# A change to a kernel

A Trainium2 kernel in Tile for eight cores. Each change is traced through the code before it is run; then its result is given, and at the end why.

## The inputs

From the reference program:

~~~python
kernel_name = 'mk_prb_d1_jaxref_r2_63489b'
~~~

The reference program's inputs, by name, type and shape, before any split over the cores:

~~~text
L0_attn_x: bfloat16 [8, 1024, 512]
L0_attn_W_in: bfloat16 [512, 2048]
L0_attn_conv_w: bfloat16 [1024, 1, 4]
L0_attn_conv_b: bfloat16 [1024]
L0_attn_W_x: bfloat16 [1024, 33]
L0_attn_A_log: bfloat16 [1024, 16]
L0_attn_D_param: bfloat16 [1024]
L0_attn_dt_bias: bfloat16 [1024]
L0_attn_W_out: bfloat16 [1024, 512]
L0_ffn_w_gate: bfloat16 [1408, 512]
L0_ffn_w_up: bfloat16 [1408, 512]
L0_ffn_w_down: bfloat16 [512, 1408]
~~~

## The kernel

This version passes the check below.

~~~python
import bisect
import numpy as np
import concourse.bass as bass
from concourse import mybir
from concourse.libnrt import (
    PhysicalAddress,
    get_dma_mask_from_physical,
    logical_to_physical_core_id,
)
dt = mybir.dt
BF, F32, I32, U16 = dt.bfloat16, dt.float32, dt.int32, dt.uint16
AF = mybir.ActivationFunctionType
ALU = mybir.AluOpType
AX = mybir.AxisListType
GROUPS = [list(range(8))]
CORES = ("core_a", "core_b", "hbm")
MAGIC = 1.5 * 2.0**22
TIE = 1.0 - 2.0**-21
def input_shard_spec():
    return {
        "L0_attn_x": (CORES, None, None),
        "L0_ffn_w_gate": (CORES, None),
        "L0_ffn_w_up": (CORES, None),
        "L0_ffn_w_down": (CORES, None),
    }
def kernel(tc, ins, outs):
    nc = tc.nc
    out = outs[0]
    T, DM, DI, NS, NI = 1024, 512, 1024, 16, 1408
    KD = DI // 128
    KM = DM // 128
    TT = T // 128
    CH = 512
    CHUNKS = [(0, 512), (512, 384), (896, 128)]
    SG = 4
    JB = 88
    x_d = ins["L0_attn_x"]
    cD = nc.dram_tensor("c_rows", [NS, T], BF)
    zD = nc.dram_tensor("z_rows", [128, KD, T], BF)
    xcD = nc.dram_tensor("xc_rows", [128, KD, T], BF)
    ident_d = nc.inline_tensor(np.eye(128, dtype=np.float32), name="ident_f32")
    v, act, pool_e, pe, sp = nc.vector, nc.scalar, nc.gpsimd, nc.tensor, nc.sync
    with (
        tc.sbuf_pool(name="const", bufs=1) as cp,
        tc.psum_pool(name="ps", bufs=1) as pp,
    ):
        def bank(tag, dtype=F32, shape=None):
            bufs = {"g": 3, "bu": 3, "y": 2}[tag]
            if shape is None:
                shape = [128, 512] if dtype == F32 else [128, 1024]
            return pp.tile(shape, dtype, tag=tag, bufs=bufs, name="ps_" + tag)
        rot = [0]
        def anybank(dtype=F32, shape=None):
            rot[0] += 1
            return bank(["bu", "y", "bu", "y", "bu"][rot[0] % 5], dtype, shape)
        ident = cp.tile([128, 128], BF, name="ident")
        pool_e.dma_start(out=ident[:], in_=ident_d[:])
        ident32 = cp.tile([128, 128], F32, name="ident32")
        alog = cp.tile([128, KD * NS], BF, name="alog")
        act.dma_start(out=alog[:], in_=ins["L0_attn_A_log"].rearrange("(p k) s -> p (k s)", k=KD))
        Aneg = cp.tile([128, KD * NS], F32, name="Aneg")
        cb_b = cp.tile([128, KD], BF, name="cb_b")
        cbias = cp.tile([128, KD], F32, name="cbias")
        dp_b = cp.tile([128, KD], BF, name="dp_b")
        db_b = cp.tile([128, KD], BF, name="db_b")
        dbias = cp.tile([128, KD], F32, name="dbias")
        cw_b = cp.tile([128, KD, 4], BF, name="cw_b")
        wx = cp.tile([128, KD, 33], BF, name="wx")
        diagD = cp.tile([128, KD, 128], BF, name="diagD")
        state = cp.tile([128, KD * NS], BF, name="state")
        xqT = cp.tile([128, KM, T], BF, name="xqT")
        dtt = cp.tile([128, KD, T], BF, name="dtt")
        uT = cp.tile([128, TT, DI], BF, name="uT")
        uTv = uT[:].rearrange("p t (k q) -> p t k q", k=KD)
        Bt = cp.tile([128, TT, NS], BF, name="Bt")
        identr = cp.tile([128, 128, SG], BF, name="identr")
        pool_e.tensor_copy(identr[:], ident[:].unsqueeze(2).to_broadcast([128, 128, SG]))
        mine = cp.tile([128, 2112], BF, name="mine", tag="mine")
        dBs = {}
        def diag_b(ci, g, t):
            if t == 0:
                dBs[ci, g] = cp.tile([128, CH // 128, 128, SG], BF, name="dB", bufs=NS // SG)
            b = Bt[:, CHUNKS[ci][0] // 128 + t, g * SG : g * SG + SG]
            v.tensor_tensor(dBs[ci, g][:, t], identr[:], b.unsqueeze(1).to_broadcast([128, 128, SG]), ALU.mult)
        def load_c(c0, n, g):
            b = cp.tile([128, SG, CH], BF, name="cB", bufs=NS // SG)
            sp.dma_start(out=b[:, :, 0:n], in_=cD[g * SG : g * SG + SG, c0 : c0 + n].partition_broadcast(128))
            return b
        front_pool = tc.sbuf_pool(name="front", bufs=1, side="right")
        fp = front_pool.__enter__()
        if True:
            early_pool = tc.sbuf_pool(name="early", bufs=1)
            ep = early_pool.__enter__()
            xin = ep.tile([128, TT, DM], BF, name="xin")
            def load_x(h):
                sp.dma_start(
                    out=xin[:, 2 * h : 2 * h + 2, :],
                    in_=x_d[0, 256 * h : 256 * h + 256, :].rearrange("(a p) f -> p a f", p=128),
                )
            load_x(0)
            load_x(1)
            win_d = ins["L0_attn_W_in"].rearrange("(k p) n -> p k n", p=128)
            winx = fp.tile([128, KM, DI], BF, name="win")
            winz = fp.tile([128, KM, DI], BF, name="winz")
            sp.dma_start(out=winx[:], in_=win_d[:, :, 0:DI])
            sp.dma_start(out=cw_b[:], in_=ins["L0_attn_conv_w"].rearrange("(p k) o c -> p k (o c)", k=KD))
            sp.dma_start(out=cb_b[:], in_=ins["L0_attn_conv_b"].rearrange("(p k) -> p k", k=KD))
            sp.dma_start(out=db_b[:], in_=ins["L0_attn_dt_bias"].rearrange("(p k) -> p k", k=KD))
            sp.dma_start(out=dp_b[:], in_=ins["L0_attn_D_param"].rearrange("(p k) -> p k", k=KD))
            sp.dma_start(out=wx[:], in_=ins["L0_attn_W_x"].rearrange("(p k) s -> p k s", k=KD))
            load_x(2)
            load_x(3)
            sp.dma_start(out=ident32[:], in_=ident_d[:])
            wgu = ep.tile([88, 4, DM], BF, name="wgu")
            sp.dma_start(out=wgu[:, 0:2, :], in_=ins["L0_ffn_w_gate"].rearrange("(e p) f -> p e f", p=88))
            sp.dma_start(out=wgu[:, 2:4, :], in_=ins["L0_ffn_w_up"].rearrange("(e p) f -> p e f", p=88))
            wd = ep.tile([64, NI], BF, name="wd")
            sp.dma_start(out=wd[:], in_=ins["L0_ffn_w_down"][:, :])
            sp.dma_start(out=winz[:], in_=win_d[:, :, DI:])
            plan = []
            later = []
            TS = 46.5
            def ev(t, fn, *args):
                if t >= TS:
                    later.append((int((t - TS) / 1.25), fn, args))
                else:
                    plan.append((t, len(plan), fn, args))
            E = lambda slot: TS + 1.25 * slot + 0.1
            def sl(slot, fn, *args):
                later.append((slot, fn, args))
            xnT = fp.tile([128, KM, T], BF, name="xnT")
            stats = fp.tile([128, TT, 6], F32, name="stats")
            mv = fp.tile([128, TT, 2], F32, name="mv")
            rstd = fp.tile([128, TT], F32, name="rstd")
            nmr = fp.tile([128, TT], F32, name="nmr")
            eps = fp.tile([128, 1], F32, name="eps")
            halo = fp.tile([128, KD, 4], BF, name="halo")
            xcs = {}
            wxv = winx[:].rearrange("p m (q k) -> p m k q", k=KD)
            S = {}
            def ln_stats(t):
                v.bn_stats(stats[:, t, :], xin[:, t, :])
                v.bn_aggr(mv[:, t, :], stats[:, t, :])
            def ln_sqrt(hs):
                act.activation(rstd[:, hs], mv[:, hs, 1], AF.Sqrt, bias=eps[:])
            def ln_rec(hs):
                v.reciprocal(rstd[:, hs], rstd[:, hs])
                v.scalar_tensor_tensor(nmr[:, hs], mv[:, hs, 0], -1.0, rstd[:, hs], ALU.mult, ALU.mult)
            def ln_norm(t):
                xnb = S["xnb", t] = ep.tile([128, DM], BF, name="xnb", bufs=2)
                v.tensor_scalar(xnb[:], xin[:, t, :], rstd[:, t : t + 1], nmr[:, t : t + 1], ALU.mult, ALU.add)
            def ln_tr(t):
                tp = S["lt", t] = bank("g", BF, [128, KM, 128])
                for k in range(KM):
                    pe.transpose(tp[:, k, :], S["xnb", t][:, 128 * k : 128 * k + 128], ident[:])
                del S["xnb", t]
            def ln_ev(t):
                act.copy(xnT[:, :, 128 * t : 128 * t + 128], S.pop(("lt", t))[:])
            ev(0, v.memset, eps[:], 1e-5)
            for h in range(4):
                b = 11 + 1.5 * h + (3 if h > 1 else 0)
                hs = slice(2 * h, 2 * h + 2)
                for i in range(2):
                    ev(b + 0.7 * i, ln_stats, 2 * h + i)
                ev(b + 1.6, ln_sqrt, hs)
                ev(b + 2.1, ln_rec, hs)
                for i in range(2):
                    ev(b + 2.3 + 0.2 * i, ln_norm, 2 * h + i)
                    ev(b + 2.6 + 0.4 * i, ln_tr, 2 * h + i)
                    ev(b + 3.2 + 0.4 * i, ln_ev, 2 * h + i)
            def small():
                v.tensor_copy(cbias[:], cb_b[:])
                v.tensor_copy(dbias[:], db_b[:])
            def conv_w(k):
                cwd = S["cwd", k] = ep.tile([128, 4, 128], BF, name="cwd", bufs=8)
                pool_e.tensor_tensor(
                    cwd[:],
                    ident[:].unsqueeze(1).to_broadcast([128, 4, 128]),
                    cw_b[:, k].unsqueeze(2).to_broadcast([128, 4, 128]),
                    ALU.mult,
                )
            def xb_mm(k, c):
                if k == 0:
                    xcs[c] = fp.tile([128, KD, 512], BF, name="xc", bufs=1)
                ps = S["xb", k, c] = anybank() if c == 0 else bank("g")
                for m in range(KM):
                    pe.matmul(ps[:], wxv[:, m, k, :], xnT[:, m, 512 * c : 512 * c + 512], start=(m == 0), stop=(m == KM - 1))
            def xb_ev(k, c):
                xbp = S["xbp", k, c] = ep.tile([128, 516], BF, name="xbp", bufs=2)
                if c:
                    pool_e.tensor_copy(xbp[:, 0:4], halo[:, k, :])
                else:
                    pool_e.memset(xbp[:, 0:4], 0.0)
                act.copy(xbp[:, 4:516], S.pop(("xb", k, c))[:])
                if c == 0:
                    pool_e.tensor_copy(halo[:, k, :], xbp[:, 512:516])
            def xb_conv(k, c):
                ps2 = S["cv", k, c] = anybank() if c == 0 else bank("g")
                xbp, cwd = S.pop(("xbp", k, c)), S["cwd", k]
                for j in range(4):
                    pe.matmul(ps2[:], cwd[:, j, :], xbp[:, 1 + j : 513 + j], start=(j == 0), stop=(j == 3))
                if c:
                    del S["cwd", k]
            def xb_silu(k, c):
                act.activation(xcs[c][:, k, :], S.pop(("cv", k, c))[:], AF.Identity if c else AF.Silu, bias=cbias[:, k : k + 1])
            def xb_silu1(h):
                act.activation(xcs[1][:, 4 * h : 4 * h + 4, :], xcs[1][:, 4 * h : 4 * h + 4, :], AF.Silu)
            ev(16.0, small)
            X0, XK = 18.5, 2.4
            for k in range(KD):
                b = X0 + XK * k
                ev(13 + k, conv_w, k)
                ev(b, xb_mm, k, 0)
                ev(b + 1.2, xb_ev, k, 0)
                ev(b + 4.5, xb_conv, k, 0)
                ev(b + 5.7, xb_silu, k, 0)
                sl(11 + 2 * k, xb_mm, k, 1)
                sl(12 + 2 * k, xb_ev, k, 1)
                sl(14 + 2 * k, xb_conv, k, 1)
                sl(15 + 2 * k, xb_silu, k, 1)
            for h in range(2):
                sl(30, xb_silu1, h)
            def q_tiles(key, nb, P, tg, nbuf):
                S[key] = (
                    ep.tile([128, 32], F32, name=tg + "q_s", bufs=2)[0:P, 0:nb],
                    ep.tile([128, 32], F32, name=tg + "q_r", bufs=2)[0:P, 0:nb],
                    ep.tile([128, 512], F32, name=tg + "q_v", bufs=nbuf)[0:P, 0 : nb * 16],
                    ep.tile([128, 512], F32, name=tg + "q_m", bufs=nbuf)[0:P, 0 : nb * 16],
                )
            t3 = lambda a: a.rearrange("p (b j) -> p b j", j=16)
            over = lambda a: a.unsqueeze(2).to_broadcast([a.shape[0], a.shape[1], 16])
            def q_scale(key, src, i):
                scale, rinv, va, ma = S[key]
                if i == 0:
                    v.tensor_reduce(scale, t3(src()), axis=AX.X, op=ALU.max, apply_absolute_value=True)
                elif i == 1:
                    v.tensor_scalar(scale, scale, 1.0 / 6.0, 1e-12, ALU.mult, ALU.max)
                elif i == 2:
                    v.reciprocal(rinv, scale)
                else:
                    v.tensor_scalar(rinv, rinv, TIE, None, ALU.mult)
            def q_div(key, src, eng):
                scale, rinv, va, ma = S[key]
                eng.tensor_tensor(t3(va), t3(src()), over(rinv), ALU.mult)
            def q_magic(key, i):
                scale, rinv, va, ma = S[key]
                if i == 0:
                    v.tensor_scalar(ma.bitcast(I32), va.bitcast(I32), 0x7F800000, None, ALU.bitwise_and)
                else:
                    v.tensor_scalar(ma, ma, 1.0, MAGIC, ALU.max, ALU.mult)
            def q_round(key, dst, eng, i):
                scale, rinv, va, ma = S[key]
                if i < 2:
                    eng.tensor_tensor(va, va, ma, (ALU.add, ALU.subtract)[i])
                else:
                    eng.tensor_tensor(dst(), t3(va), over(scale), ALU.mult)
                    del S[key]
            def quant_steps(key, src, dst, eng):
                steps = [(q_scale, key, src, i) for i in range(4)] + [(q_div, key, src, eng)]
                return steps + [(q_magic, key, i) for i in range(2)] + [(q_round, key, dst, eng, i) for i in range(3)]
            mgu = mine[:, 0:1408].rearrange("p (k m j b) -> p k m j b", k=KM, m=2, j=16)
            wdq = ep.tile([64, 16, JB], BF, name="wdq")
            def wq(i):
                src = wgu[:, i, :] if i < 4 else wd[:, 512 * (i - 4) : min(512 * (i - 3), NI)]
                P, nb = (88, 32) if i < 4 else (64, min(32, JB - 32 * (i - 4)))
                if i < 4:
                    S["wgq", i] = ep.tile([88, DM], BF, name="wgq", bufs=2)
                    dst = t3(S["wgq", i][:])
                else:
                    dst = wdq[:, :, 32 * (i - 4) : 32 * (i - 4) + nb].rearrange("p j b -> p b j")
                key = ("wq", i)
                b, st = WQ[i]
                ev(b, q_tiles, key, nb, P, "w", 1)
                for j, f in enumerate(quant_steps(key, lambda: src, lambda: dst, v)):
                    ev(b + st * j, *f)
            def wq_tr(m):
                tp = S["wt", m] = bank("g", BF, [128, KM, 2, 88])
                for k in range(KM):
                    for e in range(2):
                        pe.transpose(tp[:, k, e, :], S["wgq", 2 * m + e][:, 128 * k : 128 * k + 128], ident[0:88, 0:88])
            def wq_ev(m):
                tp = S.pop(("wt", m))
                for k in range(KM):
                    v.tensor_copy(
                        mgu[:, k, m].rearrange("p j b -> p b j"),
                        tp[:, k].rearrange("p e q -> p (e q)").rearrange("p (b j) -> p b j", j=16),
                    )
            def wd_tr():
                tp = S["wdt"] = bank("g", BF, [128, 11, 64])
                wdqf = wdq[:].rearrange("p j b -> p (j b)")
                for q in range(11):
                    pe.transpose(tp[:, q, :], wdqf[:, 128 * q : 128 * q + 128], ident[0:64, 0:64])
            def wd_ev():
                v.tensor_copy(mine[:, 1408:2112].rearrange("p (q n) -> p q n", n=64), S.pop("wdt")[:])
            WQ = [(20.5, 0.7), (27.7, 0.75), (35.4, 0.75)] + [(E(1 + 10 * i), 1.25) for i in range(4)]
            for i in range(7):
                wq(i)
            for m in range(2):
                ev(WQ[2 * m + 1][0] + 10 * WQ[2 * m + 1][1], wq_tr, m)
                ev(WQ[2 * m + 1][0] + 10 * WQ[2 * m + 1][1] + 2, wq_ev, m)
            sl(42, wd_tr)
            sl(44, wd_ev)
            def xq_in(t):
                xnf = S["xnf", t] = ep.tile([128, DM], F32, name="xnf", bufs=2)
                act.activation(xnf[:], xin[:, t, :], AF.Identity, scale=rstd[:, t : t + 1], bias=nmr[:, t : t + 1])
                q_tiles(("xq", t), 32, 128, "x", 1)
                S["xqd", t] = ep.tile([128, DM], BF, name="xq", bufs=2)
            def xq_tr(t):
                tp = S["xt", t] = bank("g", BF, [128, KM, 128])
                for k in range(KM):
                    pe.transpose(tp[:, k, :], S["xqd", t][:, 128 * k : 128 * k + 128], ident[:])
                del S["xqd", t]
            def xq_ev(t):
                act.copy(xqT[:, :, 128 * t : 128 * t + 128], S.pop(("xt", t))[:])
            def xq(t, b, lead, st, mg, late):
                ev(b - lead, xq_in, t)
                pos = [b + st * o for o in (1, 2, 3, 4, 4.2, mg, mg + 1, mg + 1.1, mg + 1.2, mg + 1.3)]
                steps = quant_steps(("xq", t), lambda: S["xnf", t][:], lambda: t3(S["xqd", t][:]), pool_e)
                for p, f in zip(pos, steps):
                    ev(p, *f)
                ev(b + late, xq_tr, t)
                ev(b + late + 2.5, xq_ev, t)
            for t in range(TT):
                if t < 3:
                    xq(t, 28.0 + 6.5 * t, 5.0, 0.75, 10.0, 14.0)
                else:
                    xq(t, E((0, 7, 14, 20, 26)[t - 3] + 1), 2.5, 1.25, 8.5, 18.5)
            def wx_dt(c, k):
                if k == 0:
                    S["dt", c] = bank("g")
                pe.matmul(S["dt", c][:], wx[:, k, 32:33].to_broadcast([128, 128]), xcs[c][:, k, :], start=(k == 0), stop=(k == KD - 1))
            def wx_b(c):
                psb = S["b", c] = bank("bu" if c == 0 else "g")
                for t in range(4):
                    for k in range(KD):
                        pe.matmul(psb[:, NS * t : NS * t + NS], xcs[c][:, k, 128 * t : 128 * t + 128], wx[:, k, 0:NS], start=(k == 0), stop=(k == KD - 1))
            def wx_bev(c):
                act.copy(Bt[:, 4 * c : 4 * c + 4, :], S.pop(("b", c))[:, 0 : 4 * NS].rearrange("p (t s) -> p t s", s=NS))
            def wx_c(c):
                psc = S["c", c] = bank("bu" if c == 0 else "g")
                for k in range(KD):
                    pe.matmul(psc[0:NS, :], wx[:, k, NS : 2 * NS], xcs[c][:, k, :], start=(k == 0), stop=(k == KD - 1))
            def wx_cev(c):
                crow = fp.tile([128, 512], BF, name="u", bufs=2)[0:NS, :]
                act.copy(crow, S.pop(("c", c))[0:NS, :])
                sp.dma_start(out=cD[:, 512 * c : 512 * c + 512], in_=crow)
            WX = X0 + XK * KD + 5.0
            for k in range(KD):
                ev(X0 + XK * k + (8.6 if k < KD - 1 else 6.5), wx_dt, 0, k)
            ev(WX + 0.3, wx_b, 0)
            ev(WX + 1.0, wx_bev, 0)
            ev(WX + 1.1, wx_c, 0)
            sl(0, wx_cev, 0)
            sl(50, wx_b, 1)
            sl(52, wx_bev, 1)
            sl(52, wx_c, 1)
            sl(54, wx_cev, 1)
            for k in range(KD):
                sl(56, wx_dt, 1, k)
            wz = lambda m, k: winz[:].rearrange("p m (q k) -> p m k q", k=KD)[:, m, k, :]
            def z_mm(k, c):
                ps = S["z", k] = bank("g")
                for m in range(KM):
                    pe.matmul(ps[:], wz(m, k), xnT[:, m, 512 * c : 512 * c + 512], start=(m == 0), stop=(m == KM - 1))
            def z_ev(k, c):
                if k == 0:
                    S["zs", c] = fp.tile([128, KD, 512], BF, name="zs", bufs=1)
                act.copy(S["zs", c][:, k, :], S.pop(("z", k))[:])
            def z_silu(h, c):
                hs = slice(4 * h, 4 * h + 4)
                act.activation(S["zs", c][:, hs, :], S["zs", c][:, hs, :], AF.Silu)
                sp.dma_start(out=zD[:, hs, 512 * c : 512 * c + 512], in_=S["zs", c][:, hs, :])
            for c, s0, st in ((0, 0, 8), (1, 35, 12)):
                for k in range(KD):
                    sl(s0 + st * k // 8, z_mm, k, c)
                    sl(s0 + st * k // 8 + 2, z_ev, k, c)
                for h in range(2):
                    sl(s0 + st + 2, z_silu, h, c)
            def sp_xc(c):
                sp.dma_start(out=xcD[:, :, 512 * c : 512 * c + 512], in_=xcs[c][:])
            def soft(c, k):
                act.activation(dtt[:, k, 512 * c : 512 * c + 512], S["dt", c][:], AF.Softplus, bias=dbias[:, k : k + 1])
            def u_mul(c, k):
                u = S["u", c, k] = fp.tile([128, 512], BF, name="u", bufs=2)
                v.tensor_tensor(u[:], dtt[:, k, 512 * c : 512 * c + 512], xcs[c][:, k, :], ALU.mult)
            def u_tr(c, k):
                u = S.pop(("u", c, k))
                tp = S["ut", c, k] = bank("g", BF, [128, 4, 128])
                for t in range(4):
                    pe.transpose(tp[:, t, :], u[:, 128 * t : 128 * t + 128], ident[:])
            def u_ev(c, k):
                v.tensor_copy(uTv[:, c * 4 : c * 4 + 4, k, :], S.pop(("ut", c, k))[:])
            SB = WX + 0.5
            for k in range(KD):
                plan.append((SB + 0.6 * k, len(plan), soft, (0, k)))
                if k == 0:
                    for o, f in ((0.9, u_mul), (1.6, u_tr), (2.4, u_ev)):
                        plan.append((SB + o, len(plan), f, (0, k)))
                else:
                    for o, f in ((0, u_mul), (0, u_tr), (1, u_ev)):
                        sl(k + o, f, 0, k)
                sl(59, soft, 1, k)
                for o, f in ((0, u_mul), (0, u_tr), (1, u_ev)):
                    sl(63 + k // 2 + o, f, 1, k)
            sl(0, sp_xc, 0)
            sl(67, sp_xc, 1)
            def a_exp():
                act.activation(Aneg[:], alog[:], AF.Exp)
            def a_neg():
                v.tensor_scalar(Aneg[:], Aneg[:], -1.0, None, ALU.mult)
            S["warm"] = fp.tile([128, 1], F32, name="warm")
            def silu_table():
                act.activation(S["warm"][:], eps[:], AF.Silu)
            ev(10, a_exp)
            ev(17, a_neg)
            ev(20.3, silu_table)
            def diag_d():
                pool_e.tensor_tensor(
                    diagD[:],
                    ident[:].unsqueeze(1).to_broadcast([128, KD, 128]),
                    dp_b[:].unsqueeze(2).to_broadcast([128, KD, 128]),
                    ALU.mult,
                )
            ev(23, diag_d)
            for g in range(NS // SG):
                for t in range(4):
                    plan.append((WX + 2.5 + g + 0.1 * t, len(plan), diag_b, (0, g, t)))
            ET = mybir.EngineType
            with tc.manual_schedule(engines={ET.PE, ET.Activation, ET.DVE, ET.Pool}):
                for _, _, fn, args in sorted(plan, key=lambda e: e[:2]):
                    fn(*args)
            pools = [None, None]
            NG = NS // SG
            slots = [(ci, k, g, si) for ci in range(len(CHUNKS)) for k in range(KD) for g in range(NG) for si in range(SG)]
            PER = KD * NS
            SLOT_US = {512: 1.5, 384: 0.9, 256: 0.6, 128: 0.34}
            stime = [0.0]
            for ci, _, _, _ in slots:
                stime.append(stime[-1] + SLOT_US[CHUNKS[ci][1]])
            events = {}
            def at(slot, fn):
                events.setdefault(max(slot, 0), []).append(fn)
            def at_us(t, fn):
                at(min(bisect.bisect_left(stime, t), len(slots) + 40), fn)
            cBs, dAs, bus, hhs, yps, xts, zts, ygs, obs = {}, {}, {}, {}, {}, {}, {}, {}, {}
            ffn_t = {}
            def ctx(ci):
                c0, n = CHUNKS[ci]
                return c0, n, slice(c0, c0 + n), n // 128, c0 // 128
            LAST = len(CHUNKS) - 1
            wst = cp.tile([128, KD * NS], BF, name="wst")
            dt0 = cp.tile([128, KD], F32, name="dt0")
            def carry(k):
                ks = slice(k * NS, k * NS + NS)
                if k == 0:
                    act.copy(dt0[:], dtt[:, :, CHUNKS[LAST][0]])
                act.activation(wst[:, ks], Aneg[:, ks], AF.Exp, scale=dt0[:, k : k + 1])
                pool_e.tensor_tensor(wst[:, ks], wst[:, ks], state[:, ks], ALU.mult)
            dA4 = []
            def do_exp(j):
                ci, k, g, si = slots[j]
                c0, n, cs, nt, T0 = ctx(ci)
                col = k * NS + g * SG + si
                if ci == LAST:
                    G = (j - LAST * PER) // SG
                    if si == 0 and G < 5:
                        dA4.append(cp.tile([128, CH], BF, name="dA", bufs=LEXP + 1))
                        v.memset(dA4[G][:].rearrange("p (s t) -> p s t", s=SG)[:, :, 0], 0.0)
                    act.activation(
                        dA4[G % 5][:, 128 * si + 1 : 128 * si + 128], dtt[:, k, c0 + 1 : c0 + n], AF.Exp,
                        scale=Aneg[:, col : col + 1],
                    )
                    return
                x = int(ci > 0)
                dA = cp.tile([128, CH], BF, name="dA", bufs=LEXP + 1)
                act.activation(dA[:, 0 : n + x], dtt[:, k, c0 - x : c0 + n], AF.Exp, scale=Aneg[:, col : col + 1])
                dAs[j] = dA
            def lbu(j):
                return LBU + 2 if slots[j][0] == LAST else LBU
            def do_bu(j):
                ci, k, g, si = slots[j]
                c0, n, cs, nt, T0 = ctx(ci)
                if ci == LAST and si:
                    return
                bu = bank("bu")
                bus[j] = bu
                col = k * NS + g * SG + si
                if ci == LAST:
                    bu4 = bu[:].rearrange("p (s t) -> p s t", s=SG)
                    dB = dBs[ci, g][:, 0].rearrange("p q s -> p s q")
                    pe.matmul(bu4[:, :, 0], uTv[:, T0, k, :], dB[:, :, 0], start=True, stop=False)
                    pe.matmul(bu4[:, :, 0], ident[:], wst[:, col : col + SG], start=False, stop=True)
                    pe.matmul(bu4[:, :, 1:], uTv[:, T0, k, :], dB[:, :, 1:], start=True, stop=True)
                    return
                x = int(ci > 0)
                if x:
                    pe.matmul(bu[:, 0:1], ident[:], state[:, col : col + 1], start=True, stop=True)
                for t in range(nt):
                    pe.matmul(bu[:, x + 128 * t : x + 128 * t + 128], uTv[:, T0 + t, k, :], dBs[ci, g][:, t, :, si], start=True, stop=True)
            def do_scan(j):
                ci, k, g, si = slots[j]
                c0, n, cs, nt, T0 = ctx(ci)
                x = int(0 < ci < LAST)
                G = j // SG
                if si == 0 and ci < LAST:
                    hhs[G] = cp.tile([128, SG, CH], BF, name="hh", bufs=4)
                elif si == 0 and G % 2 == 0:
                    hhs[G] = hhs[G + 1] = mp.tile([128, 2, CH], BF, name="hhL", tag="hv", bufs=2)
                if ci < LAST:
                    v.tensor_tensor_scan(
                        hhs[j // SG][:, si, 0 : n + x], dAs.pop(j)[:, 0 : n + x], bus.pop(j)[:, 0 : n + x],
                        0.0, ALU.mult, ALU.add,
                    )
                elif si == SG - 1:
                    dA = dA4[(j - LAST * PER) // SG % 5]
                    v.tensor_tensor_scan(hhs[G][:, G % 2, :], dA[:], bus.pop(j - si)[:], 0.0, ALU.mult, ALU.add)
            def states(G):
                ci = slots[G * SG][0]
                n = CHUNKS[ci][1]
                x = int(0 < ci < LAST)
                if ci == LAST:
                    return hhs[G][:, G % 2, :].rearrange("p (s t) -> p s t", s=SG)
                return hhs[G][:, :, x : n + x]
            def do_hc(G):
                ci, k, g, _ = slots[G * SG]
                c0, n, cs, nt, T0 = ctx(ci)
                hh = states(G)
                if ci + 1 < len(CHUNKS):
                    pool_e.tensor_copy(state[:, k * NS + g * SG : k * NS + g * SG + SG], hh[:, :, n - 1])
                final = ci == LAST and (G % 6 == 0 or G >= len(slots) // SG - 2)
                (v if final else pool_e).tensor_tensor(hh, hh, cBs[ci, g][:, :, 0:n], ALU.mult)
            def do_yacc(G, si):
                ci, k, g, _ = slots[G * SG]
                c0, n, cs, nt, T0 = ctx(ci)
                if g == 0 and si == 0:
                    yps[ci, k] = bank("y")
                    pe.matmul(yps[ci, k][:, 0:n], diagD[:, k, :], xts.pop((ci, k))[:, 0:n], start=True, stop=False)
                pe.matmul(yps[ci, k][:, 0:n], ident[:], states(G)[:, si, :], start=False, stop=(g == NG - 1 and si == SG - 1))
                if si == SG - 1:
                    hhs.pop(G)
            def do_yg(ci, k):
                c0, n, cs, nt, T0 = ctx(ci)
                if k == 0:
                    pool, tag = ((cp, "ygA"), (pools[1], "ygB"))[ci % 2]
                    ygs[ci] = pool.tile([128, KD, n], BF, name=f"yg{ci}", tag=tag, bufs=1)
                yg, yp, zt = ygs[ci][:, k, 0:n], yps.pop((ci, k))[:, 0:n], zts.pop((ci, k))[:, 0:n]
                if ci == LAST or (ci == 1 and k == KD - 1):
                    v.tensor_tensor(yg, yp, zt, ALU.mult)
                else:
                    act.copy(yg, yp)
                    at(16 * KD * ci + 16 * k + 32, lambda: v.tensor_tensor(yg, yg, zt, ALU.mult))
            def do_loads(ci, k):
                c0, n, cs, nt, T0 = ctx(ci)
                xts[ci, k] = cp.tile([128, CH], BF, name="xtl", bufs=2)
                sp.dma_start(out=xts[ci, k][:, 0:n], in_=xcD[:, k, cs])
            def do_load_z(ci, k):
                c0, n, cs, nt, T0 = ctx(ci)
                zts[ci, k] = cp.tile([128, CH], BF, name="ztl", bufs=2)
                sp.dma_start(out=zts[ci, k][:, 0:n], in_=zD[:, k, cs])
            def do_loads_all(ci):
                c0, n, cs, nt, T0 = ctx(ci)
                xa = mp.tile([128, KD, n], BF, name="xa", tag="hg", bufs=2)
                sp.dma_start(out=xa[:], in_=xcD[:, :, cs])
                za = mp.tile([128, KD, n], BF, name="za", tag="hu", bufs=2)
                sp.dma_start(out=za[:], in_=zD[:, :, cs])
                for k in range(KD):
                    xts[ci, k], zts[ci, k] = xa[:, k, :], za[:, k, :]
            def load_c_last():
                c0, n, cs, nt, T0 = ctx(LAST)
                for h, tag in enumerate(("hb", "hm")):
                    b = mp.tile([128, 2, SG, n], BF, name="cL", tag=tag, bufs=1)
                    sp.dma_start(
                        out=b[:].rearrange("p g s t -> p (g s) t"),
                        in_=cD[2 * SG * h : 2 * SG * h + 2 * SG, cs].partition_broadcast(128),
                    )
                    for g in range(2):
                        cBs[LAST, 2 * h + g] = b[:, g]
            def ffn_mm(t, u):
                jg, m = u // 2, u % 2
                if u == 0:
                    ffn_t[t] = {
                        "h0": mp.tile([128, NI], BF, name="hg", bufs=2),
                        "h1": mp.tile([128, NI], BF, name="hu", bufs=2),
                    }
                ps = bank("g")
                for k in range(KM):
                    pe.matmul(ps[:, 0:352], xqT[:, k, 128 * t : 128 * t + 128], ev_gu[:, k, m, 4 * jg : 4 * jg + 4], start=(k == 0), stop=(k == KM - 1))
                ffn_t[t]["ps", u] = ps
            def ffn_ev(t, u):
                jg, m = u // 2, u % 2
                act.copy(ffn_t[t][f"h{m}"][:, 352 * jg : 352 * jg + 352], ffn_t[t].pop(("ps", u))[:, 0:352])
            def ffn_silu(t):
                act.activation(ffn_t[t]["h0"][:], ffn_t[t]["h0"][:], AF.Silu)
            def ffn_q(t, i):
                d = ffn_t[t]
                if i == 0:
                    hb = d["hb"] = mp.tile([128, NI], BF, name="hb", bufs=1)
                    v.tensor_tensor(hb[:], d["h0"][:], d["h1"][:], ALU.mult)
                elif i == 1:
                    v.tensor_scalar(d["h1"][:].bitcast(U16), d["hb"][:].bitcast(U16), 0x7FFF, None, ALU.bitwise_and)
                elif i < 6:
                    w = NI >> (i - 1)
                    v.tensor_tensor(d["h1"][:, 0:w], d["h1"][:, 0:w], d["h1"][:, w : 2 * w], ALU.max)
                elif i == 6:
                    sc = d["sc"] = mp.tile([128, JB], BF, name="sc", bufs=2)
                    v.tensor_scalar(sc[:], d["h1"][:, 0:JB], 1.0 / 6.0, 1e-12, ALU.mult, ALU.max)
                elif i == 7:
                    rc = d["rc"] = mp.tile([128, JB], BF, name="rc", bufs=1)
                    with nc.allow_low_precision(reason="the bf16 reciprocal multiplies bf16 values"):
                        v.reciprocal(rc[:], d["sc"][:])
                elif i == 8:
                    hv = d["hv"] = mp.tile([128, NI], BF, name="hv", bufs=2)
                    v.tensor_tensor(j3(hv[:]), j3(d["hb"][:]), d["rc"][:].unsqueeze(1).to_broadcast([128, 16, JB]), ALU.mult)
                elif i == 9:
                    hm = d["hm"] = mp.tile([128, NI], BF, name="hm", bufs=1)
                    v.tensor_scalar(hm[:].bitcast(U16), d["hv"][:].bitcast(U16), 0x7F80, None, ALU.bitwise_and)
                else:
                    v.tensor_scalar(d["hm"][:], d["hm"][:], 1.0, 96.0, ALU.max, ALU.mult)
            j3 = lambda a: a.rearrange("p (j b) -> p j b", b=JB)
            def ffn_q7(t, op):
                d = ffn_t[t]
                pool_e.tensor_tensor(d["hv"][:], d["hv"][:], d["hm"][:], op)
            def ffn_q8(t):
                d = ffn_t[t]
                v.tensor_tensor(j3(d["hv"][:]), j3(d["hv"][:]), d["sc"][:].unsqueeze(1).to_broadcast([128, 16, JB]), ALU.mult)
            def ffn_tr(t, h):
                d = ffn_t[t]
                if h == 0:
                    d["hT"] = mp.tile([128, 11, 128], BF, name="hT", bufs=1)
                    d["xr"] = mp.tile([128, DM], BF, name="xr", bufs=1)
                    sp.dma_start(out=d["xr"][:], in_=x_d[0, 128 * t : 128 * t + 128, :])
                q0, q1 = ((0, 6), (6, 11))[h]
                tp = d["tp", h] = bank("g", BF, [128, 6, 128])
                for q in range(q0, q1):
                    pe.transpose(tp[:, q - q0, :], d["hv"][:, 128 * q : 128 * q + 128], ident[:])
            def ffn_trc(t, h):
                d = ffn_t[t]
                q0, q1 = ((0, 6), (6, 11))[h]
                act.copy(d["hT"][:, q0:q1, :], d.pop(("tp", h))[:, 0 : q1 - q0, :])
            def ffn_dn(t, i):
                d = ffn_t[t]
                if i == 0:
                    d["po"] = bank("g")
                for q in range(4 * i, min(4 * i + 4, 11)):
                    pe.matmul(d["po"][:], d["hT"][:, q, :], ev_d[:, q], start=(q == 0), stop=False)
                if i == 2:
                    pe.matmul(d["po"][:], ident[:], d["xr"][:], start=False, stop=True)
            def ffn_out(t):
                act.copy(ffnx[:, t, :], ffn_t.pop(t)["po"][:])
            def wo_start(ci, t, q):
                if q == 0:
                    obs[ci, t] = bank("g")
                qs = slice(128 * q, 128 * q + 128)
                pe.matmul(obs[ci, t][:, qs], ident32[:], ffnx[:, ctx(ci)[4] + t, qs], start=(q == 0), stop=False)
            def wo_mm(ci, t, k):
                pe.matmul(obs[ci, t][:], ygs[ci][:, k, 128 * t : 128 * t + 128], wout[:, k, :], start=False, stop=(k == KD - 1))
            def wo_add(ci, t):
                if t == 0:
                    obs[ci] = cp.tile([128, CH // 128, DM], BF, name="ob", tag="mine")
                act.copy(obs[ci][:, t, :], obs.pop((ci, t))[:])
            def deliver(ci):
                c0, n, cs, nt, T0 = ctx(ci)
                ob = obs[ci]
                gath = ap.tile([128, 8, CH // 128, DM], BF, name="gath", tag="big")
                with tc.collective(replica_groups=GROUPS, shared_outs=[gath[:]], sems=1, stream=f"out{ci}") as cc:
                    for arm in tc.SwitchCoreId([mybir.EngineType.Pool], n=128):
                        r = arm.logical % 8
                        root = logical_to_physical_core_id(arm.logical - r, arm.node_id_4)
                        rpa = PhysicalAddress.from_phys(root, node_id=arm.node_id_4)
                        if r:
                            cc.remote_dma(
                                gath[:, r, 0:nt], ob[:, 0:nt], remote_sem=cc.sems[0], pid=rpa.pnc, routing_id=rpa.rid,
                                dma_engine_mask=get_dma_mask_from_physical(int(arm) % 128, root),
                            )
                        else:
                            cc.wait_entry_barrier(synchronizes=[gath[:]])
                            m = 0
                            for q in range(1, 8):
                                qp = logical_to_physical_core_id(arm.logical + q, arm.node_id_4)
                                m += bin(get_dma_mask_from_physical(qp, root)).count("1")
                            cc.wait_inc(cc.sems[0], m, acquire=[gath[:]])
                pid = nc.sync.partition_id()
                o_v = out[:, cs, :].rearrange("r (t p) f -> r p t f", p=128)
                sp.dma_start(out=o_v[0], in_=ob[:, 0:nt])
                if ci == LAST:
                    sp.dma_start(out=o_v[1:8, :, 0].rearrange("r p f -> p r f"), in_=gath[:, 1:8, 0], cond=(pid < 1))
                else:
                    for r in range(1, 8):
                        sp.dma_start(out=o_v[r], in_=gath[:, r, 0:nt], cond=(pid < 1))
            PH1, PH2 = 47, 69
            NSL = len(slots)
            LEXP, LBU = 6, 2
            for j, (ci, k, g, si) in enumerate(slots):
                G = j // SG
                if si == 0 and g == 0:
                    if ci < 2:
                        at(j - 18, lambda ci=ci, k=k: do_loads(ci, k))
                        at(max(j - 3, 13), lambda ci=ci, k=k: do_load_z(ci, k))
                    elif k == 0:
                        at(PER + 60, lambda ci=ci: do_loads_all(ci))
                if k == 0 and si == 0:
                    if ci:
                        for t in range(CHUNKS[ci][1] // 128):
                            at(j - 16 + SG - LBU + 1 + 3 * t, lambda ci=ci, g=g, t=t: diag_b(ci, g, t))
                    if ci == LAST:
                        if g == 0:
                            at(j - 28, load_c_last)
                    else:
                        at(j - 16 + 8 if ci else 0, lambda ci=ci, g=g: cBs.__setitem__((ci, g), load_c(CHUNKS[ci][0], CHUNKS[ci][1], g)))
                if si == SG - 1:
                    at(j + 1, lambda G=G: do_hc(G))
                    for i in range(SG):
                        at(j + SG + 4 + i, lambda G=G, i=i: do_yacc(G, i))
                    if g == NG - 1:
                        at(j + 2 * SG + 5, lambda ci=ci, k=k: do_yg(ci, k))
            t0, PT, WO1 = 103.5, 16.5, 108
            for k in range(KD):
                at(LAST * PER + 16 * k - 14, lambda k=k: carry(k))
            for t in range(TT):
                b = t0 + PT * t
                for u in range(8):
                    at_us(b + 4 + 1.5 * u, lambda t=t, u=u: ffn_mm(t, u))
                    at_us(b + 5.6 + 1.5 * u, lambda t=t, u=u: ffn_ev(t, u))
                at_us(b + 16.5, lambda t=t: ffn_silu(t))
                for i in range(11):
                    at_us(b + 21 + 1.2 * i, lambda t=t, i=i: ffn_q(t, i))
                at_us(b + 34, lambda t=t: ffn_q7(t, ALU.add))
                at_us(b + 40, lambda t=t: ffn_q7(t, ALU.subtract))
                at_us(b + 47, lambda t=t: ffn_q8(t))
                for h in range(2):
                    at_us(b + 54 + 1.5 * h, lambda t=t, h=h: ffn_tr(t, h))
                    at_us(b + 56 + 1.5 * h, lambda t=t, h=h: ffn_trc(t, h))
                for i in range(3):
                    at_us(b + 59.5 + 1.5 * i, lambda t=t, i=i: ffn_dn(t, i))
                at_us(b + 65, lambda t=t: ffn_out(t))
            for ci, (c0, n) in enumerate(CHUNKS):
                nt = n // 128
                if ci == 0:
                    for t in range(nt):
                        j0 = bisect.bisect_left(stime, t0 + PT * 7 + (0.5, 17, 25, 33)[t])
                        for q in range(4):
                            at(j0 + q // 2, lambda ci=ci, t=t, q=q: wo_start(ci, t, q))
                        for k in range(KD):
                            at(j0 + 2 + k // 2, lambda ci=ci, t=t, k=k: wo_mm(ci, t, k))
                        at(j0 + 7, lambda ci=ci, t=t: wo_add(ci, t))
                    at_us(t0 + PT * 7 + 73, lambda ci=ci: deliver(ci))
                else:
                    js = ci * PER + (WO1 if ci == 1 else 24)
                    for t in range(nt):
                        for q in range(4):
                            at(js + 4 * t + q, lambda ci=ci, t=t, q=q: wo_start(ci, t, q))
                    js += 4 * nt
                    for k in range(KD):
                        for t in range(nt):
                            jj = max(js + nt * k + t, ci * PER + 16 * k + 15 + 2 * SG + 11 + t)
                            at(jj, lambda ci=ci, t=t, k=k: wo_mm(ci, t, k))
                    for t in range(nt):
                        at(jj + (4 if ci == 1 else 0) + t, lambda ci=ci, t=t: wo_add(ci, t))
                    at(jj + 6 + nt, lambda ci=ci: deliver(ci))
            early_events = {}
            for slot, fn, args in later:
                early_events.setdefault(slot, []).append(lambda fn=fn, args=args: fn(*args))
            for slot, fns in early_events.items():
                events[slot] = fns + events.get(slot, [])
            def run(j0, j1):
                with tc.manual_schedule(engines={ET.PE, ET.Activation, ET.DVE, ET.Pool}):
                    if j0 == 0:
                        for j in range(LEXP):
                            do_exp(j)
                        for j in range(LBU):
                            do_bu(j)
                    for j in range(j0, j1):
                        if j + LEXP < NSL:
                            do_exp(j + LEXP)
                        for i in range(j, min(j + 8, NSL)):
                            if i - lbu(i) == j:
                                do_bu(i)
                        if j < NSL:
                            do_scan(j)
                        for fn in events.pop(j, ()):
                            fn()
            run(0, PH1)
            early_pool.__exit__(None, None, None)
            main_pool = tc.sbuf_pool(name="main", bufs=1, reuse_waits="tile")
            ap = pools[1] = main_pool.__enter__()
            every = ap.tile([128, 8, 2112], BF, name="every", tag="big")
            with tc.collective(replica_groups=GROUPS, shared_outs=[every[:]], sems=1) as cc:
                cc.remote_dma_broadcast_einops(every[:], mine[:], remote_sem=cc.sems[0], repeat="R p f -> S p R f")
                cc.wait_inc(cc.sems[0], 16, acquire=[every[:]])
            ev_gu = every[:, :, 0:1408].rearrange("p r (k m j b) -> p k m j r b", k=KM, m=2, j=16)
            ev_d = every[:, :, 1408:2112].rearrange("p r (q n) -> p q r n", n=64)
            run(PH1, PH2)
            front_pool.__exit__(None, None, None)
            mid_pool = tc.sbuf_pool(name="mid", bufs=1, side="right", reuse_waits="tile")
            mp = mid_pool.__enter__()
            pools[0] = mp
            ffnx = mp.tile([128, TT, DM], F32, name="ffnx")
            wout = mp.tile([128, KD, DM], BF, name="wout")
            sp.dma_start(out=wout[:], in_=ins["L0_attn_W_out"].rearrange("(p k) n -> p k n", k=KD))
            run(PH2, max(NSL, max(events) + 1))
            mid_pool.__exit__(None, None, None)
            main_pool.__exit__(None, None, None)
~~~

## The check

Each version is built for the chip and then run in the instruction-level simulator with its race detector on. The run must end, and the outputs must be finite and agree with the reference within bounds. A version can fail by a data race, a semaphore race, a deadlock, NaN or inf, wrong values, a read of memory that it has not written, or a refusal by the build. The simulator fills memory that was never written with NaN and refuses most reads of bytes that still belong to an earlier tile. Tile gives a tile its slot at its first write; tiles of one tag take their slots in the order in which the code first writes them, while other ready work may be reordered; a deadlock over slots is found when the kernel is built.

## Change 1, to the kernel above

~~~diff
--- before.py
+++ after.py
@@ -457,17 +457,28 @@
                 act.activation(wst[:, ks], Aneg[:, ks], AF.Exp, scale=dt0[:, k : k + 1])
                 pool_e.tensor_tensor(wst[:, ks], wst[:, ks], state[:, ks], ALU.mult)
             dA4 = []
+            zero4 = cp.tile([128, SG], BF, name="zero4")
+            pool_e.memset(zero4[:], 0.0)
+            NDA = 11
+            def eslot(j):
+                if j < LAST * PER:
+                    return j - LEXP
+                return max(j - 4 * NDA + 4, 0 if j < LAST * PER + 24 else 244 + (j - LAST * PER - 24) // 2)
             def do_exp(j):
                 ci, k, g, si = slots[j]
                 c0, n, cs, nt, T0 = ctx(ci)
                 col = k * NS + g * SG + si
                 if ci == LAST:
                     G = (j - LAST * PER) // SG
-                    if si == 0 and G < 5:
-                        dA4.append(cp.tile([128, CH], BF, name="dA", bufs=LEXP + 1))
-                        v.memset(dA4[G][:].rearrange("p (s t) -> p s t", s=SG)[:, :, 0], 0.0)
+                    if si == 0 and G in (0, 2, 4):
+                        two = mp.tile([128, 2, CH], BF, name="dA2", tag=("hg", "hu", "hT")[G // 2], bufs=(2, 2, 1)[G // 2])
+                        dA4.extend((two[:, 0], two[:, 1]))
+                    elif si == 0 and 6 <= G < NDA:
+                        dA4.append(cp.tile([128, CH], BF, name="dA", bufs=LEXP + 1)[:])
+                    if si == 0 and G < NDA:
+                        act.copy(dA4[G].rearrange("p (s t) -> p s t", s=SG)[:, :, 0], zero4[:])
                     act.activation(
-                        dA4[G % 5][:, 128 * si + 1 : 128 * si + 128], dtt[:, k, c0 + 1 : c0 + n], AF.Exp,
+                        dA4[G % NDA][:, 128 * si + 1 : 128 * si + 128], dtt[:, k, c0 + 1 : c0 + n], AF.Exp,
                         scale=Aneg[:, col : col + 1],
                     )
                     return
@@ -512,8 +523,8 @@
                         0.0, ALU.mult, ALU.add,
                     )
                 elif si == SG - 1:
-                    dA = dA4[(j - LAST * PER) // SG % 5]
-                    v.tensor_tensor_scan(hhs[G][:, G % 2, :], dA[:], bus.pop(j - si)[:], 0.0, ALU.mult, ALU.add)
+                    dA = dA4[(j - LAST * PER) // SG % NDA]
+                    v.tensor_tensor_scan(hhs[G][:, G % 2, :], dA, bus.pop(j - si)[:], 0.0, ALU.mult, ALU.add)
             def states(G):
                 ci = slots[G * SG][0]
                 n = CHUNKS[ci][1]
@@ -712,7 +723,7 @@
                     for i in range(SG):
                         at(j + SG + 4 + i, lambda G=G, i=i: do_yacc(G, i))
                     if g == NG - 1:
-                        at(j + 2 * SG + 5, lambda ci=ci, k=k: do_yg(ci, k))
+                        at(j + 2 * SG + 5 + (8 if ci == 1 and k == KD - 1 else 0), lambda ci=ci, k=k: do_yg(ci, k))
             t0, PT, WO1 = 103.5, 16.5, 108
             for k in range(KD):
                 at(LAST * PER + 16 * k - 14, lambda k=k: carry(k))
@@ -745,14 +756,14 @@
                         at(j0 + 7, lambda ci=ci, t=t: wo_add(ci, t))
                     at_us(t0 + PT * 7 + 73, lambda ci=ci: deliver(ci))
                 else:
-                    js = ci * PER + (WO1 if ci == 1 else 24)
+                    js = ci * PER + (WO1 if ci == 1 else 40)
                     for t in range(nt):
                         for q in range(4):
                             at(js + 4 * t + q, lambda ci=ci, t=t, q=q: wo_start(ci, t, q))
                     js += 4 * nt
                     for k in range(KD):
                         for t in range(nt):
-                            jj = max(js + nt * k + t, ci * PER + 16 * k + 15 + 2 * SG + 11 + t)
+                            jj = max(js + nt * k + t, ci * PER + 16 * k + 15 + 2 * SG + (19 if ci == 1 and k == KD - 1 else 11) + t)
                             at(jj, lambda ci=ci, t=t, k=k: wo_mm(ci, t, k))
                     for t in range(nt):
                         at(jj + (4 if ci == 1 else 0) + t, lambda ci=ci, t=t: wo_add(ci, t))
@@ -770,8 +781,9 @@
                         for j in range(LBU):
                             do_bu(j)
                     for j in range(j0, j1):
-                        if j + LEXP < NSL:
-                            do_exp(j + LEXP)
+                        for i in range(j, min(j + 4 * NDA, NSL)):
+                            if eslot(i) == j:
+                                do_exp(i)
                         for i in range(j, min(j + 8, NSL)):
                             if i - lbu(i) == j:
                                 do_bu(i)
~~~

### Trace

1. Hunks in order.
 - `zero4` ([128,4] bf16, pool `cp`, Pool memset) is new. `NDA = 11` and `eslot` are new. The `do_exp` branch for the last chunk now takes its `dA4` buffers from `mp` tags "hg", "hu", "hT" (two groups per tile) and from "dA" for groups 6 to 10. Column zeros now come from `act.copy`.
 - `do_scan` indexes `% NDA` and takes an AP.
 - `do_yg(1, 7)` moves 8 slots later.
 - The `js` of chunk 2 goes from 24 to 40, and `wo_mm(1, t, 7)` moves 8 later.
 - The loop in `run` issues exps by `eslot`.

2. Does every exp run once? PER = 128, LAST*PER = 256, NSL = 384. For j < 256 `eslot` is j-6; 0 to 5 come from the prologue. 256 gives 216, 279 gives 239, 280 and 281 give 244, 284 gives 246, 288 gives 248. From there it is j-40, so 383 gives 343. The largest lead is 40, inside the window `range(j, j + 44)`. The function is single-valued, so each exp is issued once, and groups append to `dA4` in order 0 to 10.

3. Are the names bound in time? `mp` is entered at PH2 = 69, and the first use is slot 216. `zero4` is written by Pool before `run(0, PH1)`. `dtt` for times 896 to 1023 comes from `soft(1, k)` at slot 59, and `Aneg` is earlier still. All are written before slot 216.

4. Borrowed tags. stime is 192 us at slot 128 and rises 0.9 per slot. For t = 7, b = 219.
 - hg: the last h0 read is `ffn_q(7, 0)` at 240 us, slot 182. `xa` (slot 188) takes the buffer of t = 6, and `two` at slot 216 the one of t = 7.
 - hu: the last h1 read is `ffn_q(7, 6)` at 247.2 us, slot 190. `za` takes one at 188; G = 2 needs the other at 224.
 - hT (one buffer): the last reader is `ffn_dn(7, 2)` at 281.5 us, slot 228. G = 4 is `do_exp(272)` at slot 232.
 
 Each release precedes its claim in code order. Sizes: 2*512*2 = 2048 bytes against 2816 for the existing tiles, so the tags do not grow. The only growth is `zero4`, 8 bytes before padding; a total is not formed for that.

5. Are the new operands legal? `act.copy` writes four columns at step 128 from [128,4] bf16, SBUF to SBUF. `two[:, 0]` and the `[:]` of the "dA" tile are both [128,512] APs, so `rearrange` and the scan operand fit. Each group below 11 gets its own zeros at `si == 0`, and the exps write columns 1 to 127 of each segment. So all 512 columns are written before the scan at `si == SG - 1`, and the zeros survive later trips.

6. Reuse at distance 11. The scan of group G is at slot 256+4G+3. The first exp of group G+11 has j = 300+4G and runs at slot 260+4G. For G = 0 that is scan 259, then exp at 260. This write-after-read pair is in code order across ACT and DVE, and Tile tracks it. `G % NDA` agrees in writer and reader.

7. Can the "dA" tag deadlock? It has 7 buffers. At slot 244, exps 244 to 250 fill all seven, then group 6 wants an eighth before `do_scan(244)` is reached in code. ACT therefore waits for scan 244. Continuing by hand:
 - 245: exp 251 waits for scan 245.
 - 246: exp 252 waits for scan 246, and group 7 for scan 247.
 - 247: exp 253 waits for scan 248.
 - 248: exp 254 waits for scan 249, and group 8 for scan 250.
 - 249: exp 255 waits for scan 251, leaving 252 to 255 plus three long-lived tiles.
 - 252: group 9 waits for scan 252.
 - 256: group 10 finds room.
 
 Is any such scan behind work that ACT has yet to issue? Their exps were issued: 247 at 241, 250 at 244, 251 at 245. Their `do_bu` run at j-2: 245, 248, 249, on PE, where earlier events need only ACT work of earlier slots. The "bu" buffer for 251 is freed by scan 248.
 
 DVE events up to scan 251 are `diag_b(2, 1, 0)` at 247, which waits for PE at 245; the one at 251 follows scan 251. The yg multiplies fall at 240 and 256. None reads an ACT result of these slots. hh for scan 248 needs yacc of group 58 (slots 243 to 246); for 252, group 59 (247 to 250). Both need only Pool work. So no cycle.

8. This uses a claim whose release comes later in code. `do_bu(256)` at slot 252 makes the same kind of claim: 252, 253, 254 hold three "bu" banks. A tile waits at its first write while DVE goes on.
 
 Would strict rotation matter? By rotation, exp 255 would inherit group 6's buffer, which is held for long, and that would deadlock. Slots come from a free pool, however, so exp 255 takes the buffer freed by scan 251. This step carries the main uncertainty.

9. Moved `do_yg(1, 7)`: slot 268 becomes 276. Its bank "y" is filled by yacc at 251 to 266. `yps[2, 0]` at 267 uses the bank freed by `do_yg(1, 6)` at 252. `yps[2, 1]` at 283 needs the bank freed at 276. Order holds. `zts[1, 7]` has no successor in "ztl".

10. Moved `wo`: `wo_mm(1, t, 7)` lands at 170+112+t = 282 to 284, after yg at 276. `wo_add` is at 288 to 290 and `deliver(1)` at 293, after them. The three "g" banks are held until 288 to 290; `wo_start(2, 0, q)` now begins at 296, later than that. With 24 it would have been 280, so the shift is needed and is present. `js` becomes 300; `wo_mm(2, 0, 0)` at 300 reads yg written at 284, and k = 7 stays at 402 after `do_yg` at 396. `deliver(2)` stays at 409.

11. PSUM and same-engine order. No new PSUM access is added; the moved ones keep their banks. The zeros copy and the exps are on ACT while the reader is DVE. The Trainium skill states that engines synchronise only through semaphores; Tile generates these from the tracked accesses, including halves of one `two` tile. The page on VectorE warns of two SBUF inputs in different quadrants; all start at partition 0.

12. Weighing. No value changes: the same zeros, exps and scans, only earlier. The riskiest new access is group 8's claim of a "dA" buffer at slot 248 with exp 255 just behind it; `v.tensor_tensor_scan(hhs[j // SG][:, si, 0 : n + x], dAs.pop(j)...` for 250 and 251 releases the buffers without needing later ACT work. If anything fails it would be a slot deadlock at the build. The forecast is a pass.

Verdict before the run: it passes the check (chance of passing: 79 in 100).

### Result

The version passed the check.

## Why change 1 passed

A near version deadlocked:

~~~text
concourse.bass_interp.DeadlockException: Deadlock detected!
Tile ps_g_5143 (needed by I-5144, InstMatmult from kernel.py::665) is waiting for a slot of tag 'g' of pool 'ps' (bufs=3); all of that tag's slots are held by ps_g_4633, ps_g_4841, ps_g_4895.
Tile hhL_5140 (needed by I-5153, InstTensorScalarPtr from kernel.py::527) is waiting for a slot of tag 'hv' of pool 'mid' (bufs=2); all of that tag's slots are held by hhL_5072, hhL_5108.
If the tiles on a line above must be live at the same time, raise bufs= for their tag or give some of them another tag.
[cut]
~~~

From that version to this one:

~~~diff
--- before.py
+++ after.py
@@ -757,5 +757,5 @@
                     at_us(t0 + PT * 7 + 73, lambda ci=ci: deliver(ci))
                 else:
-                    js = ci * PER + (WO1 if ci == 1 else 24)
+                    js = ci * PER + (WO1 if ci == 1 else 40)
                     for t in range(nt):
                         for q in range(4):
~~~

The easiest place to break is tag "g", `bufs` 3. `obs[1, 0]` to `obs[1, 2]` hold all three banks until `wo_add(1, t)`. Delaying `do_yg(1, 7)` from slot 268 to 276 puts `wo_mm(1, t, 7)` at 282 to 284 and `wo_add(1, t)` at 288 to 290.

With `js = 256 + 40`, `wo_start(2, 0, 0)` claims a "g" bank at 296, after those releases. The near version's 24 placed it at 280. PE runs in code order, so the blocked matmul stood ahead of the `wo_mm(1, t, 7)` matmuls that must finish before the banks are freed: a cycle. The message fits: `ps_g_5143`, needed by a matmul, waits for a slot while all three "g" slots are held. They are likely the three `obs[1, t]` banks, since the message does not name the chunk. `hhL_5140` waiting on "hv" is likely a consequence, as the `do_yacc` matmuls stand behind the same PE instruction.

Before the change, `wo_mm(1, t, 7)` ran at 274 to 276 and `wo_add(1, 0)` at 280, listed ahead of `wo_start(2, 0, 0)` in that slot, so 24 was safe.

Deciding rule, from the code and the message: a tile's claim must not precede, on an in-order engine, the work its slot's release depends on.

On a chip. No chip run of this version is shown, and a pass in the simulator leaves that open.

The trace in hindsight. The forecast was right. Step 10 decided it: it gave 282 to 284, 288 to 290 and 296, and said that "With 24 it would have been 280, so the shift is needed". The near run confirms that. No step that the verdict rests on is false; in step 12, "only earlier" holds for the exps and zeros alone, since each scan keeps its slot and the moved `do_yg` and `wo` steps come later. Recounted: `eslot(292)` is 252, `eslot(296)` is 256, and the "dA" waits of step 7 hold. The result settles the doubt of step 8 whether "dA" slots rotate strictly or come from a free pool: a rotation would have made `exp 255` wait for group 6's buffer, and the version passed. Step 12 named the "dA" claim as riskiest; the near run broke at "g" instead, which step 10 had closed.

To carry over. When a step that closes a PSUM accumulation is moved later, recompute the slots of its last matmul and its evacuation, and check that the next claim of the same full tag comes after that matmul in the in-order PE stream.
